# A change to a kernel

A Trainium2 kernel in Tile for eight cores. Each change is traced through the code before it is run; then its result is given, and at the end why.

## The inputs

From the reference program:

~~~python
kernel_name = 'mk_conv_seq_d1_conv_nhwc256_r2_4ada1e'
~~~

The reference program's inputs, by name, type and shape, before any split over the cores:

~~~text
x: bfloat16 [16, 32, 32, 128]
L0_conv_ln_gamma: bfloat16 [128]
L0_conv_ln_beta: bfloat16 [128]
L0_conv_mlp_w1: bfloat16 [32, 4]
L0_conv_mlp_b1: bfloat16 [32]
L0_conv_mlp_w2: bfloat16 [4, 32]
L0_conv_mlp_b2: bfloat16 [4]
L0_conv_in_w: bfloat16 [256, 128]
L0_conv_in_b: bfloat16 [256]
L0_conv_gru_wih_f: bfloat16 [384, 256]
L0_conv_gru_whh_f: bfloat16 [384, 128]
L0_conv_gru_bih_f: bfloat16 [384]
L0_conv_gru_bhh_f: bfloat16 [384]
L0_conv_gru_wih_b: bfloat16 [384, 256]
L0_conv_gru_whh_b: bfloat16 [384, 128]
L0_conv_gru_bih_b: bfloat16 [384]
L0_conv_gru_bhh_b: bfloat16 [384]
L0_conv_out_w: bfloat16 [128, 256]
L0_conv_out_b: bfloat16 [128]
~~~

## The kernel

This version passes the check below.

~~~python
import numpy as np
import ml_dtypes
import concourse.bass as bass
import concourse.tile as tile
from concourse import mybir
from concourse.libnrt import PhysicalAddress, get_dma_mask_from_physical, logical_to_physical_core_id
from contextlib import ExitStack
F32, BF16, F16, I32, I16 = mybir.dt.float32, mybir.dt.bfloat16, mybir.dt.float16, mybir.dt.int32, mybir.dt.int16
AF = mybir.ActivationFunctionType
ALU = mybir.AluOpType
AX = mybir.AxisListType.X
L, K, NCH, G = 16, 20, 64, 2
NG = 70
NC = {"f": 64, "b": 65}
DEL = 14
PIECES = {7: (0, [6, 7]), 9: (1, [4, 5, 8, 9]), 11: (2, [2, 3, 10, 11]), 13: (3, [0, 1, 12, 13]), 15: (4, [14, 15])}
PHI = {
    "f": dict(Rx=(-462, 20), Rq=(-399, 146), Ru=(-182, 177), HNx=(-778, -304), HNq=(-530, -31), HNu=(126, 282), Zx=(-192, -346), Zh=(258, 543), Nx=(828, 909), NI=(990, 1325), r=(-513, -609), z=(261, -404), n=(763, 589), t=(-1384, -1154), q=(-1146, -944), u=(-653, -217), h=(-269, 401)),
    "b": dict(Rx=(20, 286), Rq=(35, 304), Ru=(134, 514), HNx=(-303, 82), HNq=(209, 535), HNu=(338, 573), Zx=(601, -109), Zh=(663, 598), Nx=(1069, 1157), NI=(1136, 1489), r=(-374, -483), z=(470, 335), n=(836, 638), t=(-1347, -1140), q=(-996, -900), u=(-364, 112), h=(347, 427)),
    "o": dict(om0=(400, 1664), om1=(1186, 716), oe0=(800, 694), oe1=(1586, 551)),
}
NEEDS = {
    "Rq": [("Rx", 0), ("q", -1)], "Ru": [("Rq", 0), ("Rx", 0), ("u", -1)], "HNq": [("HNx", 0), ("q", -1)],
    "HNu": [("HNq", 0), ("HNx", 0), ("u", -1)], "Zh": [("Zx", 0), ("h", -1)], "NI": [("Nx", 0), ("t", 0)],
    "r": [("Ru", 0), ("Rx", 0)], "z": [("Zh", 0), ("Zx", 0)], "n": [("NI", 0)], "t": [("HNu", 0), ("HNx", 0), ("r", 0)],
    "q": [("z", 0), ("h", -1)], "u": [("z", 0), ("n", 0)], "h": [("u", 0), ("q", 0)],
    "Rx": [("n", -1)], "Nx": [("r", 0)], "Zx": [("z", -1)], "HNx": [("t", -1)],
}
def input_shard_spec():
    return {"x": (("core_a", "core_b", "hbm"), None, None, None)}
def _consts():
    p = np.arange(128)
    i, row, half = p % 2, p // 4, (p // 2) % 2
    srow = np.zeros((128, 32), np.float32)
    srow[p, row] = 1
    edge = np.zeros((128, 32), np.float32)
    for r in range(1, 31):
        edge[row == r + 1, r] = 1
        edge[row == r - 1, r] = -1
    mask = np.zeros((128, 2, 2, 16), np.float32)
    mask[p, i, half, :] = 1
    R = np.zeros((32, 34), np.float32)
    src = np.clip((np.arange(32, dtype=np.float32) + 0.5) * np.float32(34 / 32) - 0.5, 0, 33)
    i0 = np.floor(src).astype(int)
    i1 = np.minimum(i0 + 1, 33)
    w = src - i0
    R[np.arange(32), i0] += 1 - w
    R[np.arange(32), i1] += w
    P = np.zeros((34, 32), np.float32)
    P[np.arange(1, 33), np.arange(32)] = 1
    P[0, 1] = 1
    P[33, 30] = 1
    AT = np.zeros((128, 32), np.float32)
    AT[:32] = (R @ P).T
    wv = np.full(32, 3.0, np.float32)
    wv[[0, 31]] = 2
    W = np.zeros((128, 32), np.float32)
    W[:32] = np.outer(wv, wv) / 9.0 / 1024.0
    e127 = np.zeros((128, 128), np.float32)
    e127[0, 127] = 1
    pack = np.concatenate([srow, edge, mask.reshape(128, 64), AT, -AT, W], axis=1).astype(np.float32)
    idb = np.concatenate([np.eye(128), e127], axis=1).astype(ml_dtypes.bfloat16)
    return pack, idb
def kernel(tc, ins, outs):
    nc = tc.nc
    x, out = ins["x"], outs[0]
    P = lambda n: ins["L0_conv_" + n]
    pack, idb = _consts()
    packT = nc.inline_tensor(pack, name="c_pack")
    idbT = nc.inline_tensor(idb, name="c_idb")
    V, S, T, GP = nc.vector, nc.scalar, nc.tensor, nc.gpsimd
    PS = bass.MemoryType.PSUM
    fl = lambda ap: ap.rearrange("p a b -> p (a b)")
    with ExitStack() as es:
        per = es.enter_context(tc.tile_pool(name="per", bufs=1))
        wrk = es.enter_context(tc.tile_pool(name="wrk", bufs=3))
        S.preload_act_table(AF.Sqrt)
        xh = per.tile([128, 16, 128], BF16, name="xh")
        xq = x[:, :, :, :].flatten().rearrange("(i c t e) -> i c t e", i=2, c=64, t=16)
        idt = per.tile([128, 256], BF16, name="idt")
        h0_, h1_ = slice(0, 8), slice(8, 16)
        nc.sync.dma_start(out=xh[0:128:2, h0_], in_=xq[0][:, h0_])
        nc.scalar.dma_start(out=xh[1:128:2, h0_], in_=xq[1][:, h0_])
        nc.sync.dma_start(out=idt[:], in_=idbT[:, :])
        nc.scalar.dma_start(out=xh[1:128:2, h1_], in_=xq[1][:, h1_])
        nc.sync.dma_start(out=xh[0:128:2, h1_], in_=xq[0][:, h1_])
        wih, whh, brow = {}, {}, {}
        for d in "fb":
            wih[d] = per.tile([128, 3, 256], BF16, name="wih" + d)
            whh[d] = per.tile([128, 3, 128], BF16, name="whh" + d)
            brow[d] = per.tile([1, 768], BF16, name="brow" + d)
        inw = per.tile([128, 2, 128], BF16, name="inw")
        oww = per.tile([128, 256], BF16, name="oww")
        identb, e127 = idt[:, 0:128], idt[0:1, 128:256]
        cp = per.tile([128, 224], F32, name="cp")
        gcol = per.tile([128, 1], BF16, name="gcol")
        gb = per.tile([128, 2, 128], BF16, name="gb")
        inb = per.tile([128, 2], BF16, name="inb")
        w1 = per.tile([32, 32, 4], BF16, name="w1")
        b1 = per.tile([1, 32], BF16, name="b1")
        w2 = per.tile([32, 4], BF16, name="w2")
        b2 = per.tile([1, 4], BF16, name="b2")
        ob = per.tile([128, 128], BF16, name="ob")
        row = lambda n: P(n)[:].rearrange("(a k) -> a k", a=1)
        with nc.allow_non_contiguous_dma(reason="small parameter rows"):
            GP.dma_start(out=gcol[:], in_=P("ln_gamma")[:].rearrange("(p k) -> p k", k=1))
            nc.scalar.dma_start(out=wih["f"][:], in_=P("gru_wih_f")[:, :].rearrange("(k p) d -> p k d", p=128))
            nc.sync.dma_start(out=wih["b"][:], in_=P("gru_wih_b")[:, :].rearrange("(k p) d -> p k d", p=128))
            nc.sync.dma_start(out=inw[:], in_=P("in_w")[:, :].rearrange("(k p) c -> p k c", p=128))
            GP.dma_start(out=gb[:, 0, :], in_=P("ln_gamma")[:].partition_broadcast(128))
            GP.dma_start(out=gb[:, 1, :], in_=P("ln_beta")[:].partition_broadcast(128))
            GP.dma_start(out=cp[:], in_=packT[:, :])
            for d in "fb":
                nc.sync.dma_start(out=brow[d][:, 0:384], in_=row("gru_bih_" + d))
                nc.sync.dma_start(out=brow[d][:, 384:768], in_=row("gru_bhh_" + d))
            GP.dma_start(out=inb[:], in_=P("in_b")[:].rearrange("(k p) -> p k", p=128))
            GP.dma_start(out=w1[:].rearrange("p a b -> p (a b)"), in_=P("mlp_w1")[:, :].flatten().partition_broadcast(32))
            GP.dma_start(out=w2[:], in_=P("mlp_w2")[:, :].rearrange("a b -> b a"))
            GP.dma_start(out=b2[:], in_=row("mlp_b2"))
            GP.dma_start(out=b1[:], in_=row("mlp_b1"))
            nc.sync.dma_start(out=whh["f"][:], in_=P("gru_whh_f")[:, :].rearrange("(k p) d -> p k d", p=128))
            nc.sync.dma_start(out=whh["b"][:], in_=P("gru_whh_b")[:, :].rearrange("(k p) d -> p k d", p=128))
            nc.sync.dma_start(out=oww[:], in_=P("out_w")[:, :])
            GP.dma_start(out=ob[:], in_=P("out_b")[:].partition_broadcast(128))
        srow, edge, msk = cp[:, 0:32], cp[:, 32:64], cp[:, 64:128].rearrange("p (a b) -> p a b", a=4)
        AT, nAT, Wt = cp[0:32, 128:160], cp[0:32, 160:192], cp[0:32, 192:224]
        WxT, WhT, WhN, wT = {}, {}, {}, {}
        for d in "fb":
            wT[d] = per.tile([128, 2, 384], F16, name="wT" + d)
            WxT[d] = per.tile([128, 512], F16, name="WxT" + d)
            WhT[d] = per.tile([128, 384], F16, name="WhT" + d)
            WhN[d] = per.tile([128, 256], F16, name="WhN" + d)
        sb = lambda nm, shp, dt=F32: per.tile(shp, dt, name=nm)
        WoT = sb("WoT", [128, 2, 128], F16)
        ident16 = sb("ident16", [128, 128], F16)
        ones = sb("ones", [1, 128])
        o32 = sb("o32", [32, 128])
        dgx = sb("dgx", [128, 2, 32])
        xT = sb("xT", [128, 16, 64, G], F16)
        xD = sb("xD", [128, 16, 64, G], F16)
        xS = sb("xS", [128, 16, NG, G], F16)
        xnh = sb("xnh", [128, 16, 128], F16)
        xr = sb("xr", [128, 16, 128], BF16)
        V.memset(xnh[:, :, 127:128], 1.0)
        V.memset(ones[:], 1.0)
        onesb = sb("onesb", [1, 128], BF16)
        V.memset(onesb[:], 1.0)
        V.memset(o32[:], 1.0)
        V.memset(dgx[:], 0.0)
        V.memset(xS[:, :, 0:2, :], 0.0)
        V.memset(xS[:, :, 66:NG, :], 0.0)
        E = mybir.EngineType
        flag = sb("flag", [128, G], I16)
        def mkD(t, n=1, step=1, e=V):
            sl = bass.ds(t, n, step=step) if n > 1 else slice(t, t + 1)
            src_ = xT[:].rearrange("p a (r l h) i -> p l h a r i", r=2, l=16, h=2)[:, sl].bitcast(I32)
            e.tensor_tensor(
                xD[:, sl].rearrange("p l (h a r) i -> p l h a r i", h=2, a=16).bitcast(I32),
                src_, xT[:, sl].rearrange("p l (h a r) i -> p l h a r i", h=2, a=16).bitcast(I32), ALU.bitwise_xor)
        def select(t, n=1, step=1, e=V):
            sl = bass.ds(t, n, step=step) if n > 1 else slice(t, t + 1)
            e.scalar_tensor_tensor(
                xS[:, sl, 2:66, :].bitcast(I32), xD[:, sl].bitcast(I32), flag[:].bitcast(I32), xT[:, sl].bitcast(I32),
                ALU.bitwise_and, ALU.bitwise_xor)
        with tc.tile_pool(name="pp", bufs=3, space=PS) as pp, tc.tile_pool(name="pt", bufs=3, space=PS) as pt, tc.tile_pool(name="pg", bufs=2, space=PS) as pg, tc.manual_schedule(engines={E.PE, E.Activation, E.DVE}):
            X = sb("X", [128, 2, 128])
            X16 = sb("X16", [128, 2, 128], F16)
            xb2 = sb("xb2", [128, 2])
            junk = sb("junk", [128, 128])
            for k2 in range(2):
                GP.tensor_tensor(X[:, k2, :], inw[:, k2, :], gb[:, 0, :], ALU.mult)
                GP.tensor_scalar(X16[:, k2, 0:127], X[:, k2, 0:127], X[:, k2, 127:128], None, ALU.subtract)
            w1c = sb("w1c", [32, 3, 32])
            w2d = sb("w2d", [32, 1, 3])
            b2d = sb("b2d", [1, 1, 3])
            w1h = sb("w1h", [32, 32])
            def small():
                GP.tensor_scalar(w1h[:], w1[:, :, 2], 0.5, None, ALU.mult)
                for q in range(2):
                    GP.tensor_tensor(w1c[:, q, :], w1h[:], w1[:, :, q], ALU.add)
                GP.tensor_copy(w1c[:, 2, :], w1[:, :, 3])
                for src_, dst_, np_ in ((w2, w2d, 32), (b2, b2d, 1)):
                    GP.tensor_tensor(dst_[:, 0, 0:1], src_[:, 1:2], src_[:, 0:1], ALU.subtract)
                    GP.tensor_tensor(dst_[:, 0, 1:3], src_[:, 1:2].to_broadcast([np_, 2]), src_[:, 2:4], ALU.subtract)
            gs_ps = pg.tile([128, 16, 1], F32, name="gs_ps", tag="pg")
            def raw(b):
                ps = pt.tile([128, 4, 128], F32, name="psr", tag="pt")
                for j in range(4):
                    T.matmul(ps[:, j, :], xh[:, b * 4 + j, :], identb, start=True, stop=True)
                S.copy(xr[:, b * 4 : b * 4 + 4, :], ps[:])
            def gam(b):
                for t in range(b * 4, b * 4 + 4):
                    T.matmul(gs_ps[:, t, :], xr[:, t, :], gcol[:], start=True, stop=True)
            pst = {}
            def wtr(d, k2):
                ps = pp.tile([128, 512], F32, name="ps", tag="pp")
                for k3 in range(3):
                    T.matmul(ps[:, k3 * 128 : k3 * 128 + 128], wih[d][:, k3, k2 * 128 : k2 * 128 + 128], identb, start=True, stop=True)
                pst[d, k2] = ps
            def wev(d, k2):
                S.copy(wT[d][:, k2, :], pst[d, k2][:, 0:384])
            def htr(d):
                ps = pt.tile([128, 512], F32, name="ps", tag="pt")
                for k3 in range(3):
                    T.matmul(ps[:, k3 * 128 : k3 * 128 + 128], whh[d][:, k3, :], identb, start=True, stop=True)
                di = "fb".index(d)
                T.matmul(ps[:, 384:512], oww[:, di * 128 : di * 128 + 128], identb, start=True, stop=True)
                pst[d, "h"] = ps
            def hev(d):
                S.copy(WhT[d][:], pst[d, "h"][:, 0:384])
                S.copy(WoT[:, "fb".index(d), :], pst[d, "h"][:, 384:512])
            def wxb(d):
                ps = pp.tile([128, 512], F32, name="ps", tag="pp")
                br = brow[d]
                T.matmul(ps[:, 0:384], e127, br[:, 0:384], start=True, stop=False)
                T.matmul(ps[:, 0:256], e127, br[:, 384:640], start=False, stop=False)
                T.matmul(ps[:, 384:512], e127, br[:, 640:768], start=False, stop=False)
                pst[d, "x"] = ps
            def wxm(d):
                ps = pst[d, "x"]
                T.matmul(ps[:, 0:384], X16[:, 0, :], wT[d][:, 0, :], start=False, stop=False)
                T.matmul(ps[:, 0:384], X16[:, 1, :], wT[d][:, 1, :], start=False, stop=True)
            def wxe(d):
                S.copy(WxT[d][:], pst[d, "x"][:])
            for b in range(4):
                raw(b)
            st = sb("st", [128, 16, 6])
            for t in range(16):
                V.bn_stats(st[:, t, :], xh[:, t, :])
            wtr("f", 0)
            wtr("f", 1)
            for b in range(4):
                gam(b)
            wtr("b", 0)
            wev("f", 0)
            wev("f", 1)
            wtr("b", 1)
            s2, df, vs, rstd, nmr = (sb(n, [128, 16]) for n in ("s2", "df", "vs", "rstd", "nmr"))
            V.tensor_tensor(df[:], st[:, :, 1], st[:, :, 4], ALU.subtract)
            V.tensor_tensor(vs[:], st[:, :, 2], st[:, :, 5], ALU.add)
            V.tensor_tensor(s2[:], st[:, :, 1], st[:, :, 4], ALU.add)
            V.scalar_tensor_tensor(df[:], df[:], 0.25, df[:], ALU.mult, ALU.mult)
            V.tensor_scalar(vs[:], vs[:], 1.0 / 128, 1e-5, ALU.mult, ALU.add)
            V.tensor_tensor(vs[:], vs[:], df[:], ALU.add)
            S.activation(rstd[:], vs[:], AF.Sqrt)
            S.preload_act_table(AF.Sigmoid)
            gsum = sb("gsum", [128, 1])
            V.tensor_reduce(gsum[:], gb[:, 0, :], AX, ALU.add)
            V.tensor_scalar(gsum[:], gsum[:], -0.5, None, ALU.mult)
            V.tensor_copy(ident16[:], identb)
            wev("b", 0)
            wev("b", 1)
            wxb("f")
            V.reciprocal(rstd[:], rstd[:])
            gray = sb("gray", [128, 16])
            V.scalar_tensor_tensor(gray[:], s2[:], gsum[:], gs_ps[:, :, 0], ALU.mult, ALU.add)
            V.scalar_tensor_tensor(nmr[:], s2[:], -0.5, rstd[:], ALU.mult, ALU.mult)
            V.scalar_tensor_tensor(gray[:], gray[:], 1.0 / 128, rstd[:], ALU.mult, ALU.mult)
            gx = sb("gx", [128, 4, 16])
            V.tensor_tensor(gx[:], msk, gray[:].rearrange("p (a b) -> p a b", a=1).to_broadcast([128, 4, 16]), ALU.mult)
            gxi = gx[:].rearrange("p (i h) t -> p i (h t)", i=2)
            V.tensor_tensor(dgx[:, :, 1:31], gxi[:, :, 2:32], gxi[:, :, 0:30], ALU.subtract)
            def norm(t, e):
                if e == "a":
                    S.activation(xnh[:, t, 0:127], xh[:, t, 0:127], AF.Identity, bias=nmr[:, t : t + 1], scale=rstd[:, t : t + 1])
                else:
                    (V if e == "v" else GP).tensor_scalar(xnh[:, t, 0:127], xh[:, t, 0:127], rstd[:, t : t + 1], nmr[:, t : t + 1], ALU.mult, ALU.add)
            psx = {}
            def tr(b):
                psx[b] = pt.tile([128, 4, 128], F32, name="psx", tag="pt")
                for j in range(4):
                    T.matmul(psx[b][:, j, :], xnh[:, b * 4 + j, :], ident16[:], start=True, stop=True)
            def ev(b, e):
                o_ = xT[:, b * 4 : b * 4 + 4].rearrange("p a c i -> p a (c i)")
                if e == "a":
                    S.copy(o_, psx[b][:])
                else:
                    V.tensor_copy(o_, psx[b][:])
            D_ps = pg.tile([32, 2, 2, 32], F32, name="D_ps", tag="pg")
            for i in range(2):
                T.matmul(D_ps[:, 1, i, :], gxi[:, i, :], edge, start=True, stop=True)
            T.matmul(D_ps[:, 0, :, :], srow, dgx[:], start=True, stop=True)
            D = sb("D", [32, 2, 2, 32])
            S.activation(D[:], D_ps[:], AF.Abs)
            small()
            for t in (12, 13, 14, 15, 10, 11):
                norm(t, "p")
            for t in (4, 5):
                norm(t, "a")
            for t in (0, 1, 2, 3):
                norm(t, "v")
            for k2 in range(2):
                V.tensor_tensor_reduce(junk[:], inw[:, k2, :], gb[:, 1, :], 1.0, 0.0, ALU.mult, ALU.add, xb2[:, k2 : k2 + 1])
            norm(6, "v")
            V.tensor_tensor(X16[:, :, 127], xb2[:], inb[:], ALU.add)
            G_ps = pg.tile([32, 6, 32], F32, name="G_ps", tag="pg")
            T.matmul(G_ps[:, 0:2, :], AT, D[:, 0, :, :], start=True, stop=True)
            for i in range(2):
                T.matmul(G_ps[:, 2 + i, :], D[:, 1, i, :], AT, start=True, stop=True)
            for i in range(2):
                T.matmul(G_ps[:, 4 + i, :], AT, D[:, 0, i, :], start=True, stop=False)
                T.matmul(G_ps[:, 4 + i, :], D[:, 1, i, :], nAT, start=False, stop=True)
            tr(0)
            wxb("b")
            ev(0, "a")
            Gw = sb("Gw", [32, 6, 32])
            V.tensor_tensor(Gw[:], G_ps[:], Wt.rearrange("p (a b) -> p a b", a=1).to_broadcast([32, 6, 32]), ALU.mult)
            norm(7, "v")
            Ssc = sb("Ssc", [32, 6])
            V.tensor_reduce(Ssc[:], Gw[:], AX, ALU.add, apply_absolute_value=True)
            norm(8, "v")
            norm(9, "v")
            h1_ps = pg.tile([32, G], F32, name="h1_ps", tag="pg")
            T.matmul(h1_ps[:], b1[:], onesb[:, 0:2], start=True, stop=False)
            tr(1)
            ev(1, "a")
            for q in range(3):
                T.matmul(h1_ps[:], w1c[:, q, :], Ssc[:, 2 * q : 2 * q + 2], start=False, stop=(q == 2))
            lg_ps = pg.tile([128, G, 3], F32, name="lg_ps", tag="pg")
            T.matmul(lg_ps[:], ones[:], b2d[:].to_broadcast([1, 2, 3]), start=True, stop=False)
            wxm("f")
            tr(3)
            h1e = sb("h1e", [32, G, 3])
            V.scalar_tensor_tensor(h1e[:], h1_ps[:].rearrange("p (a b) -> p a b", b=1).to_broadcast([32, 2, 3]), 0.0, w2d[:].to_broadcast([32, 2, 3]), ALU.max, ALU.mult)
            T.matmul(lg_ps[:], o32[:], h1e[:], start=False, stop=True)
            tr(2)
            ev(2, "a")
            ev(3, "v")
            wxm("b")
            wxe("f")
            wxe("b")
            htr("f")
            htr("b")
            hev("f")
            hev("b")
            lgt = sb("lgt", [128, G])
            lgm = sb("lgm", [128, G])
            V.tensor_scalar(lgt[:], lg_ps[:, :, 0], 0.0, -1.0, ALU.is_gt, ALU.mult)
            V.tensor_reduce(lgm[:], lg_ps[:, :, 1:3], AX, ALU.min)
            V.scalar_tensor_tensor(flag[:], lgm[:], 0.0, lgt[:], ALU.is_ge, ALU.mult)
            mkD(1, 2, 11)
            select(1, 2, 11)
            fb, nfb = sb("fb", [128, 1, 2], F16), sb("nfb", [128, 1, 2], F16)
            GP.tensor_scalar(fb[:, 0, :], flag[:], -1.0, None, ALU.mult)
            GP.tensor_scalar(nfb[:, 0, :], flag[:], 1.0, None, ALU.add)
            for t in (14, 15, 11, 2, 10, 3, 9, 4, 8, 5, 7, 6):
                tv = wrk.tile([128, 64, 2], F16, name="tv")
                th = wrk.tile([128, 64, 2], F16, name="th")
                GP.tensor_tensor(th[:], xT[:, t], nfb[:].to_broadcast([128, 64, 2]), ALU.mult)
                GP.tensor_tensor(tv[:].rearrange("p (h a r) i -> p h a r i", h=2, a=16),
                    xT[:].rearrange("p a (r l h) i -> p l h a r i", r=2, l=16, h=2)[:, t],
                    fb[:].rearrange("p (x y z) i -> p x y z i", x=1, y=1).to_broadcast([128, 2, 16, 2, 2]), ALU.mult)
                lastsel = GP.tensor_tensor(xS[:, t, 2:66, :], th[:], tv[:], ALU.add)
        def xsend():
            for arm in tc.SwitchCoreId([mybir.EngineType.Pool], n=128):
                rank = arm.logical % 8
                me = logical_to_physical_core_id(arm.logical, arm.node_id_4, trn_type="TRN2")
                dst = logical_to_physical_core_id(arm.logical - rank, arm.node_id_4, trn_type="TRN2")
                pa_ = PhysicalAddress.from_phys(dst, node_id=arm.node_id_4)
                kw = dict(remote_sem=cc.sems[5], pid=pa_.pnc, routing_id=pa_.rid, dma_engine_mask=get_dma_mask_from_physical(me, dst))
                cc.remote_dma(xha[:, rank, :], xh[:].rearrange("p a b -> p (a b)"), **kw)
                cc.remote_dma(xSa[:, rank, :], xS[:].rearrange("p a b i -> p (a b i)"), **kw)
        def send(pc, ts):
            for arm in tc.SwitchCoreId([mybir.EngineType.Pool, mybir.EngineType.SP], n=128):
                rank = arm.logical % 8
                me = logical_to_physical_core_id(arm.logical, arm.node_id_4, trn_type="TRN2")
                dst = logical_to_physical_core_id(arm.logical - rank, arm.node_id_4, trn_type="TRN2")
                mask = get_dma_mask_from_physical(me, dst)
                pa = PhysicalAddress.from_phys(dst, node_id=arm.node_id_4)
                cc.remote_dma(
                    epc[pc][:, rank, :], ypc[pc][:], remote_sem=cc.sems[pc],
                    pid=pa.pnc, routing_id=pa.rid, dma_engine_mask=mask,
                )
                if rank == 0:
                    inc = sum(
                        bin(get_dma_mask_from_physical(logical_to_physical_core_id(arm.logical + r, arm.node_id_4, trn_type="TRN2"), dst)).count("1")
                        for r in range(8)
                    )
                    cc.wait_inc(cc.sems[pc], inc, acquire=[epc[pc][:]])
                    if pc == 4:
                        cc.wait_inc(cc.sems[5], 2 * inc, acquire=[xha[:], xSa[:]])
                    e = epc[pc][:, :, 0 : PN[pc] * 128].rearrange("p r (t c) -> p r t c", c=128)
                    for i in range(2):
                        for q in range(0, len(ts), 2):
                            nc.sync.dma_start(out=orow[i, :, :, ts[q] : ts[q] + 2, :], in_=e[i:128:2, :, q : q + 2, :])
        H = {d: per.tile([128, 16, 2 * NC[d]], F16, name="H" + d) for d in "fb"}
        PN = [2, 4, 4, 4, 2]
        PW = [256, 512, 512, 512, 258]
        ypc = [per.tile([128, PW[q]], BF16, name="ypc%d" % q) for q in range(5)]
        epc = [per.tile([128, 8, PW[q]], BF16, name="epc%d" % q) for q in range(5)]
        xha = per.tile([128, 8, 16 * 128], BF16, name="xha")
        xSa = per.tile([128, 8, 16 * NG * G], F16, name="xSa")
        HS = {d: per.tile([128, 2 * NC[d]], F16, name="HS" + d) for d in "fb"}
        dif = per.tile([128, 254], F16, name="dif")
        GP.memset(epc[4][:, :, 256:258], 0.0)
        xb = per.tile([128, 16, 128], F32, name="xb")
        orow = out[:, :, :, :].flatten().rearrange("(r i c t e) -> i c r t e", r=8, i=2, c=64, t=16)
        ccs = ExitStack()
        cc = ccs.enter_context(tc.collective(replica_groups=[list(range(8))], shared_outs=[e[:] for e in epc] + [xha[:], xSa[:]], sems=6))
        pa = ccs.enter_context(tc.tile_pool(name="pa", bufs=1, space=PS, reuse_waits="tile"))
        st_ = {}
        OFF = {"R": 0, "Z": 128, "N": 256, "HN": 384}
        WOFF = {"R": 0, "Z": 128, "HN": 256}
        hz = {}
        def xs(d, k):
            blk, t = divmod(k - K if d == "f" else DEL - 1 - (k - K), 16)
            return xS[:, t, 2 + blk : 2 + blk + NC[d], :].rearrange("p c i -> p (c i)")
        def mmx(g, d, k):
            if k >= K + L:
                return
            ti = pa.tile([128, 2 * NC["b"]], F32, name=g + d, tag=("RN" if g in ("R", "N") else g) + d)[:, 0 : 2 * NC[d]]
            st_.setdefault((d, k), {})[g] = ti
            T.matmul(ti, WxT[d][:, OFF[g] : OFF[g] + 128], xs(d, k), start=True, stop=(k == 0 and g != "N"))
        def mmq(g, d, k):
            if 1 < k < K + L:
                o_ = 0 if g == "R" else 128
                T.matmul(st_[d, k][g], WhN[d][:, o_ : o_ + 128], st_[d, k - 1]["q"][:], start=False, stop=False)
        def mmu(g, d, k):
            if 0 < k < K + L:
                T.matmul(st_[d, k][g], WhT[d][:, WOFF[g] : WOFF[g] + 128], st_[d, k - 1]["u"], start=False, stop=True)
        def mmh(d, k):
            if 0 < k < K + L:
                T.matmul(st_[d, k]["Z"], WhT[d][:, 128:256], st_[d, k - 1]["h"], start=False, stop=True)
        def new(nm, d, k):
            ti = wrk.tile([128, 2 * NC[d]], F16, name=nm + d)
            st_[d, k][nm] = ti[:]
            return ti[:]
        def hdst(d, k):
            if k == K - 1:
                st_[d, k]["h"] = HS[d][:]
                return HS[d][:]
            if k < K:
                return new("h", d, k)
            t = (k - K if d == "f" else DEL - 1 - (k - K)) % 16
            st_[d, k]["h"] = H[d][:, t, :]
            return st_[d, k]["h"]
        def a_r(d, k):
            S.activation(new("r", d, k), st_[d, k]["R"], AF.Sigmoid)
        def a_z(d, k):
            S.activation(new("z1", d, k), st_[d, k]["Z"], AF.Sigmoid, scale=-1.0)
        def v_t(d, k):
            V.tensor_tensor(new("tt", d, k), st_[d, k]["HN"], st_[d, k]["r"], ALU.mult)
        def mmi(d, k):
            T.matmul(st_[d, k]["N"], ident16[:], st_[d, k]["tt"], start=False, stop=True)
        def a_n(d, k):
            S.activation(new("n", d, k), st_[d, k]["N"], AF.Tanh)
        def v_q(d, k):
            if k > 0:
                V.scalar_tensor_tensor(new("q", d, k), st_[d, k]["z1"], 1.0, st_[d, k - 1]["h"], ALU.subtract, ALU.mult)
        def v_u(d, k):
            V.tensor_tensor(hdst(d, 0) if k == 0 else new("u", d, k), st_[d, k]["z1"], st_[d, k]["n"], ALU.mult)
            if k == 0:
                st_[d, 0]["u"] = st_[d, 0]["h"]
        def v_h(d, k):
            if k > 0:
                V.tensor_tensor(hdst(d, k), st_[d, k]["u"], st_[d, k]["q"], ALU.subtract)
        TS = {j: (13 - j, j) for j in range(7, 14)}
        TS[15] = (14, 15)
        PC = {j: PIECES[j | 1] for j in TS}
        pys, evs = {}, []
        def op_mm(j, n):
            t = TS[j][n]
            cb = 1 if t >= DEL else 0
            py = pa.tile([128, 2 * NC["b"]], F32, name="py", tag="py%d" % n)[:, 0:128]
            pys[j, n] = py
            if j == 15:
                T.matmul(py, identb, xh[:, t, :], start=True, stop=False)
                T.matmul(py, onesb[:], ob[0:1, :], start=False, stop=False)
            T.matmul(py, H["f"][:, t, :], WoT[:, 0, :], start=j < 15, stop=False)
            T.matmul(py, H["b"][:, t, 2 * cb : 2 * cb + 128], WoT[:, 1, :], start=False, stop=True)
        def op_ev(j, n):
            t = TS[j][n]
            pc, ts = PC[j]
            dst = ypc[pc][:, ts.index(t) * 128 : ts.index(t) * 128 + 128]
            if j < 14:
                yf = wrk.tile([128, 128], F32, name="yf")
                S.copy(yf[:], pys[j, n])
                GP.tensor_tensor(dst, yf[:], xb[:, t, :], ALU.add)
            else:
                S.copy(dst, pys[j, n])
            evs.append(j)
            if evs.count(j) == 2 and j in PIECES:
                send(pc, ts)
        with tc.manual_schedule(engines={E.PE, E.Activation, E.DVE}):
            FN = {
                "Rx": lambda d, k: mmx("R", d, k), "Rq": lambda d, k: mmq("R", d, k), "Ru": lambda d, k: mmu("R", d, k),
                "HNx": lambda d, k: mmx("HN", d, k), "HNq": lambda d, k: mmq("HN", d, k), "HNu": lambda d, k: mmu("HN", d, k),
                "Zx": lambda d, k: mmx("Z", d, k), "Zh": mmh, "Nx": lambda d, k: mmx("N", d, k), "NI": mmi,
                "r": a_r, "z": a_z, "n": a_n, "t": v_t, "q": v_q, "u": v_u, "h": v_h,
            }
            queues = {"P": [], "A": [], "V": []}
            for k in range(K + L):
                jp = k - K - 1
                w = int(K + 7 < k)
                for d in "fb":
                    for n, ph in PHI[d].items():
                        queues["V" if n in "tquh" else "A" if n in "rzn" else "P"].append((ph[w] + 1785 * k, n, d, k))
                if jp in TS:
                    for n, ph in PHI["o"].items():
                        queues["P" if n[1] == "m" else "A"].append((ph[w] + 1785 * k, n, "o", k))
            for q in queues.values():
                q.sort(reverse=True)
            done = set()
            def ok(n, d, k):
                if n[:2] == "om":
                    return all((h, d_, k - 1) in done for h in "h" for d_ in "fb")
                if n[:2] == "oe":
                    return ("om" + n[2], "o", k) in done
                return all(k + dk < 0 or (m, d, k + dk) in done for m, dk in NEEDS[n])
            def emit(n, d, k):
                if d == "o":
                    (op_mm if n[1] == "m" else op_ev)(k - K - 1, int(n[2]))
                    return
                if (n, d, k) == ("r", "f", 14):
                    xsend()
                if (n, d) == ("r", "f") and 8 <= k < 22:
                    xi_ = GP.tensor_tensor(xb[:, k - 8, :], xh[:, k - 8, :], ob[:], ALU.add)
                    tc.add_manual_dep(xi_.ins, lastsel.ins.name, mybir.DependencyInfo(mybir.DependencyClass.NoSync, mybir.DependencyReason.DATA), reason="after the selects")
                if (n, d, k) == ("t", "f", 0):
                    mkD(0, 2, 13)
                    select(0, 2, 13)
                FN[n](d, k)
                if n == "z" and (d, k) in (("f", 0), ("b", 1)):
                    S.mul(WhN[d][:].rearrange("p (a b) -> p a b", a=2), WhT[d][:].rearrange("p (a b) -> p a b", a=3)[:, 0:3:2, :], -1.0)
            while any(queues.values()):
                moved = False
                for q in queues.values():
                    while q and ok(*q[-1][1:]):
                        key = q.pop()[1:]
                        emit(*key)
                        done.add(key)
                        moved = True
                assert moved
            op_mm(15, 0)
            op_mm(15, 1)
            V.tensor_tensor(dif[:, 0:126], HS["f"][:, 2:128], H["f"][:, 15, 0:126], ALU.subtract)
            V.tensor_tensor(dif[:, 126:254], HS["b"][:, 0:128], H["b"][:, DEL % 16, 2:130], ALU.subtract)
            V.tensor_reduce(ypc[4][:, 256:258], dif[:].rearrange("p (a b) -> p a b", a=2), AX, ALU.max, apply_absolute_value=True)
            op_ev(15, 0)
            op_ev(15, 1)
        ccs.close()
        gt = sb("gt", [128, 1], F16)
        dmx = sb("dmx", [128, 1])
        one16 = sb("one16", [128, 1], F16)
        cnt = sb("cnt", [1, 1], I32)
        GP.memset(one16[:], 1.0)
        V.tensor_reduce(dmx[:], epc[4][:, :, 256:258], mybir.AxisListType.XY, ALU.max)
        V.tensor_scalar(gt[:], dmx[:], 2.0**-7, None, ALU.is_gt)
        with tc.tile_pool(name="pf", bufs=1, space=PS) as pf:
            cps = pf.tile([1, 1], F32, name="cps")
            T.matmul(cps[:], gt[:], one16[:], start=True, stop=True)
            V.tensor_copy(cnt[:], cps[:])
        bad = nc.values_load(cnt[:], min_val=0, max_val=128)
        with tc.If(bad > 0):
            with tc.tile_pool(name="fb", bufs=1) as fbp, tc.tile_pool(name="fw", bufs=2) as fw:
                hb_at = [(q, n) for q in (1, 2, 3, 0, 4) for n in range(PN[q])]
                eb = [epc[q][:, :, 0 : PN[q] * 128].bitcast(F16).rearrange("p r (t c i) -> p t r c i", t=PN[q], i=2) for q in range(5)]
                hc = {d: fbp.tile([128, 16, 16], F16, name="hc" + d) for d in "fb"}
                xc = {d: fbp.tile([128, 16, 8, 2], F16, name="xc" + d) for d in "fb"}
                xv = xSa[:].rearrange("p r (t c i) -> p t r c i", t=16, c=NG)
                for d in "fb":
                    V.memset(hc[d][:], 0.0)
                for d in "bf":
                    with tc.tile_pool(name="fp" + d, bufs=2, space=PS) as fp, tc.For_i(0, 64, 1) as cv:
                        ci = cv if d == "f" else 63 - cv
                        V.tensor_copy(xc[d][:], xv[:, :, :, bass.ds(ci + 2, 1), :].rearrange("p t r c i -> p t r (c i)"))
                        for t in range(16) if d == "f" else range(15, -1, -1):
                            hp = hc[d][:, (t - 1 if d == "f" else t + 1) % 16, :]
                            xi = xc[d][:, t].rearrange("p r i -> p (r i)")
                            ps_ = {g: fp.tile([128, 16], F32, name="fp" + g + d)[:] for g in ("R", "Z", "N", "HN")}
                            w_ = {n: fw.tile([128, 16], F16, name="fw" + n + d)[:] for n in ("r", "z", "t", "n", "e")}
                            for g in ("R", "Z", "HN"):
                                T.matmul(ps_[g], WxT[d][:, OFF[g] : OFF[g] + 128], xi, start=True, stop=False)
                                T.matmul(ps_[g], WhT[d][:, WOFF[g] : WOFF[g] + 128], hp, start=False, stop=True)
                            S.activation(w_["r"], ps_["R"], AF.Sigmoid)
                            S.activation(w_["z"], ps_["Z"], AF.Sigmoid, scale=-1.0)
                            V.tensor_tensor(w_["t"], ps_["HN"], w_["r"], ALU.mult)
                            T.matmul(ps_["N"], WxT[d][:, 256:384], xi, start=True, stop=False)
                            T.matmul(ps_["N"], ident16[:], w_["t"], start=False, stop=True)
                            S.activation(w_["n"], ps_["N"], AF.Tanh)
                            V.tensor_tensor(w_["e"], w_["n"], hp, ALU.subtract)
                            V.tensor_tensor(w_["e"], w_["e"], w_["z"], ALU.mult)
                            V.tensor_tensor(hc[d][:, t, :], w_["e"], hp, ALU.add)
                        if d == "f":
                            V.tensor_copy(xv[:, :, :, bass.ds(ci + 2, 1), :].rearrange("p t r c i -> p t r (c i)"), hc[d][:].rearrange("p t (r i) -> p t r i", i=2))
                        else:
                            for t, (q, n) in enumerate(hb_at):
                                V.tensor_copy(eb[q][:, n, :, bass.ds(ci, 1), :].rearrange("p r c i -> p r (c i)"), hc[d][:, t, :].rearrange("p (r i) -> p r i", i=2))
                with tc.tile_pool(name="fo", bufs=2, space=PS) as fo:
                    for r in range(8):
                        yo = fw.tile([128, 16, 128], BF16, name="yo")
                        for t in range(16):
                            py = fo.tile([128, 128], F32, name="fpy")
                            q, n = hb_at[t]
                            T.matmul(py[:], xSa[:, r, t * NG * G + 4 : t * NG * G + 132], WoT[:, 0, :], start=True, stop=False)
                            T.matmul(py[:], epc[q][:, r, n * 128 : n * 128 + 128].bitcast(F16), WoT[:, 1, :], start=False, stop=True)
                            yx = fw.tile([128, 128], F32, name="yx")
                            V.tensor_tensor(yx[:], xha[:, r, t * 128 : t * 128 + 128], ob[:], ALU.add)
                            V.tensor_tensor(yo[:, t, :], py[:], yx[:], ALU.add)
                        for i in range(2):
                            nc.sync.dma_start(out=orow[i, :, r], in_=yo[i:128:2])
~~~

## The check

Each version is built for the chip and then run in the instruction-level simulator with its race detector on. The run must end, and the outputs must be finite and agree with the reference within bounds. A version can fail by a data race, a semaphore race, a deadlock, NaN or inf, wrong values, a read of memory that it has not written, or a refusal by the build. The simulator fills memory that was never written with NaN and refuses most reads of bytes that still belong to an earlier tile. Tile gives a tile its slot at its first write; tiles of one tag take their slots in the order in which the code first writes them, while other ready work may be reordered; a deadlock over slots is found when the kernel is built.

## Change 1, to the kernel above

~~~diff
--- before.py
+++ after.py
@@ -222,6 +222,13 @@
                 T.matmul(ps[:, 0:384], X16[:, 1, :], wT[d][:, 1, :], start=False, stop=True)
             def wxe(d):
                 S.copy(WxT[d][:], pst[d, "x"][:])
+            zero = sb("zero", [128, 512], BF16)
+            V.memset(zero[:], 0.0)
+            def warm(n, w):
+                ps = pp.tile([128, 512], F32, name="ps", tag="pp")
+                for _ in range(n):
+                    T.matmul(ps[:, 0:w], zero[:, 0:128], zero[:, 0:w], start=True, stop=True)
+            warm(7, 512)
             for b in range(4):
                 raw(b)
             st = sb("st", [128, 16, 6])
@@ -248,8 +255,6 @@
             V.tensor_reduce(gsum[:], gb[:, 0, :], AX, ALU.add)
             V.tensor_scalar(gsum[:], gsum[:], -0.5, None, ALU.mult)
             V.tensor_copy(ident16[:], identb)
-            wev("b", 0)
-            wev("b", 1)
             wxb("f")
             V.reciprocal(rstd[:], rstd[:])
             gray = sb("gray", [128, 16])
@@ -277,15 +282,17 @@
                 else:
                     V.tensor_copy(o_, psx[b][:])
             D_ps = pg.tile([32, 2, 2, 32], F32, name="D_ps", tag="pg")
+            for _ in range(4):
+                T.matmul(D_ps[:], zero[:, 0:32], zero[:, 0:128], start=True, stop=True)
             for i in range(2):
                 T.matmul(D_ps[:, 1, i, :], gxi[:, i, :], edge, start=True, stop=True)
             T.matmul(D_ps[:, 0, :, :], srow, dgx[:], start=True, stop=True)
             D = sb("D", [32, 2, 2, 32])
             S.activation(D[:], D_ps[:], AF.Abs)
             small()
-            for t in (12, 13, 14, 15, 10, 11):
+            for t in (12, 13, 14, 15):
                 norm(t, "p")
-            for t in (4, 5):
+            for t in (4, 5, 10, 11):
                 norm(t, "a")
             for t in (0, 1, 2, 3):
                 norm(t, "v")
@@ -293,6 +300,8 @@
                 V.tensor_tensor_reduce(junk[:], inw[:, k2, :], gb[:, 1, :], 1.0, 0.0, ALU.mult, ALU.add, xb2[:, k2 : k2 + 1])
             norm(6, "v")
             V.tensor_tensor(X16[:, :, 127], xb2[:], inb[:], ALU.add)
+            norm(7, "v")
+            norm(8, "v")
             G_ps = pg.tile([32, 6, 32], F32, name="G_ps", tag="pg")
             T.matmul(G_ps[:, 0:2, :], AT, D[:, 0, :, :], start=True, stop=True)
             for i in range(2):
@@ -301,43 +310,43 @@
                 T.matmul(G_ps[:, 4 + i, :], AT, D[:, 0, i, :], start=True, stop=False)
                 T.matmul(G_ps[:, 4 + i, :], D[:, 1, i, :], nAT, start=False, stop=True)
             tr(0)
-            wxb("b")
             ev(0, "a")
             Gw = sb("Gw", [32, 6, 32])
             V.tensor_tensor(Gw[:], G_ps[:], Wt.rearrange("p (a b) -> p a b", a=1).to_broadcast([32, 6, 32]), ALU.mult)
-            norm(7, "v")
+            norm(9, "v")
             Ssc = sb("Ssc", [32, 6])
             V.tensor_reduce(Ssc[:], Gw[:], AX, ALU.add, apply_absolute_value=True)
-            norm(8, "v")
-            norm(9, "v")
             h1_ps = pg.tile([32, G], F32, name="h1_ps", tag="pg")
             T.matmul(h1_ps[:], b1[:], onesb[:, 0:2], start=True, stop=False)
             tr(1)
-            ev(1, "a")
+            wxm("f")
+            wxe("f")
+            ev(1, "v")
+            lg_ps = pg.tile([128, G, 3], F32, name="lg_ps", tag="pg")
+            T.matmul(lg_ps[:], ones[:], b2d[:].to_broadcast([1, 2, 3]), start=True, stop=False)
+            tr(2)
+            ev(2, "a")
             for q in range(3):
                 T.matmul(h1_ps[:], w1c[:, q, :], Ssc[:, 2 * q : 2 * q + 2], start=False, stop=(q == 2))
-            lg_ps = pg.tile([128, G, 3], F32, name="lg_ps", tag="pg")
-            T.matmul(lg_ps[:], ones[:], b2d[:].to_broadcast([1, 2, 3]), start=True, stop=False)
-            wxm("f")
             tr(3)
             h1e = sb("h1e", [32, G, 3])
             V.scalar_tensor_tensor(h1e[:], h1_ps[:].rearrange("p (a b) -> p a b", b=1).to_broadcast([32, 2, 3]), 0.0, w2d[:].to_broadcast([32, 2, 3]), ALU.max, ALU.mult)
             T.matmul(lg_ps[:], o32[:], h1e[:], start=False, stop=True)
-            tr(2)
-            ev(2, "a")
             ev(3, "v")
+            lgt = sb("lgt", [128, G])
+            lgm = sb("lgm", [128, G])
+            V.tensor_scalar(lgt[:], lg_ps[:, :, 0], 0.0, -1.0, ALU.is_gt, ALU.mult)
+            V.tensor_reduce(lgm[:], lg_ps[:, :, 1:3], AX, ALU.min)
+            V.scalar_tensor_tensor(flag[:], lgm[:], 0.0, lgt[:], ALU.is_ge, ALU.mult)
+            wev("b", 0)
+            wev("b", 1)
+            wxb("b")
             wxm("b")
-            wxe("f")
             wxe("b")
             htr("f")
             htr("b")
             hev("f")
             hev("b")
-            lgt = sb("lgt", [128, G])
-            lgm = sb("lgm", [128, G])
-            V.tensor_scalar(lgt[:], lg_ps[:, :, 0], 0.0, -1.0, ALU.is_gt, ALU.mult)
-            V.tensor_reduce(lgm[:], lg_ps[:, :, 1:3], AX, ALU.min)
-            V.scalar_tensor_tensor(flag[:], lgm[:], 0.0, lgt[:], ALU.is_ge, ALU.mult)
             mkD(1, 2, 11)
             select(1, 2, 11)
             fb, nfb = sb("fb", [128, 1, 2], F16), sb("nfb", [128, 1, 2], F16)
~~~

### Trace

1. The diff in order.
   - New `zero` [128,512] BF16 with a DVE memset; `warm(7, 512)` writes one `pp` PSUM tile before `raw`.
   - `wev("b", 0)` and `wev("b", 1)` leave their early place.
   - Four zero matmuls go into `D_ps` (tag `pg`) before its real ones.
   - `norm` of 10 and 11 moves from GpSimd to ScalarE.
   - `norm` 7 and 8 move ahead of `G_ps`; `norm` 9 goes after `Gw`.
   - `wxb("b")` leaves the place after `tr(0)`; `wxm("f")`, `wxe("f")` move behind `tr(1)`; `ev(1)` goes to DVE; `lg_ps`, `tr(2)` and `ev(2, "a")` move ahead of the `h1_ps` accumulation.
   - `lgt`, `lgm` and `flag` move up; `wev("b", ...)`, `wxb("b")` and `wxm("b")` follow them; tag `pt` is touched by the `tr` order.

2. Who writes `zero` before it is read? `V.memset(zero[:], 0.0)` covers all 512 columns on all partitions, ahead of `warm(7, 512)`. The memset has only dependency-free memsets before it on DVE, so PE's wait ends. `zero[:, 0:128]` as stationary gives M=128 and `zero[:, 0:w]` gives 512 columns: 2048 bytes of fp32, exactly one bank. The Trainium skill's PSUM page allows one bank per matmul output. Growth is 1 KiB per partition of SBUF. The large tiles (`xSa` 35840, `xha` 32768, `epc` 32800, `ypc` 4100, six activation tiles near 24960, `xb` 8192, `H` 8256) and the weights come to about 165 thousand bytes; the small tiles, `wrk` and the fallback pools bring it to about 202 thousand, against about 208 KiB (about 212,800 bytes). The extra kilobyte fits.

3. Does the `pp` tag, with 3 slots, still turn over? First writes run: warm, f0, f1, b0, b1, xf, xb.
   - warm takes slot 0, f0 slot 1, f1 slot 2.
   - b0 needs a slot. warm's only accessors are PE matmuls, already earlier on PE, so slot 0 is free without any evacuation.
   - b1 needs f0's slot: `wev("f", 0)` sits on ScalarE after the four `raw` copies, with no dependence on b1. Slot 1.
   - xf (`wxb("f")`) needs f1's slot: `wev("f", 1)` is next on ScalarE. Slot 2.
   - b0, b1 and xf are now all live. Moving `wxb("b")` matters here: in its old place it would have needed a fourth slot. Its new place follows `wxe("f")`, `wev("b", 0)` and `wev("b", 1)` in the text.
   No first write waits on something that stands behind it on its own engine.

4. Does ScalarE's program order close a cycle with PE? ScalarE: raw copies, `wev` f, Sqrt, Abs of `D_ps`, norms 4, 5, 10, 11, `ev(0)`, `wxe("f")`, `ev(2)`, `wev` b, `wxe("b")`, `hev`. PE: warm, raw, `wtr` f, `gam`, `wtr` b, `wxb("f")`, `D_ps`, `G_ps`, `tr(0)`, first `h1_ps`, `tr(1)`, `wxm("f")`, first `lg_ps`, `tr(2)`, three `h1_ps`, `tr(3)`, last `lg_ps`, `wxb("b")`, `wxm("b")`, `htr`. `wxe("f")` waits for `wxm("f")`, which waits for `tr(1)`, whose inputs are norms 4, 5 (ScalarE, earlier) and 6, 7 (DVE). `ev(2)` waits for `tr(2)`, which needs 10, 11 (ScalarE, earlier) and 8, 9. `wxm("b")` waits for `wev` b, after `ev(2)`, already fed. Each wait points backwards.

5. And DVE? Order: `gray`, `dgx`, norms 0–3, the two reductions, norm 6, X16 column 127, norms 7, 8, `Gw`, norm 9, `Ssc`, `ev(1)`, `h1e`, `ev(3)`, flags. `Gw` needs `G_ps`, issued on PE ahead of `tr(0)` and depending on `D` alone. `tr(2)` needs norm 9, which needs only `Gw` before it. `ev(1)` needs `tr(1)`, satisfied by norm 7. `h1e` needs the three `h1_ps` matmuls, which need `Ssc` and `tr(2)` ahead of them; both are behind DVE's earlier work. `ev(3)` needs `tr(3)`, whose norms 12–15 are on GpSimd. No loop appears.

6. Tag `pt`, 3 slots: raw0, raw1, raw2, raw3 (after raw0's copy), tr0, tr1, tr2 (after raw3's copy), tr3 after `ev(0)`, `htr("f")` after `ev(1)`, `htr("b")` after `ev(2)`. `ev(0)` is ahead of `wxe("f")` on ScalarE, so `tr(3)` is reachable; `ev(1)` is ahead of `h1e` on DVE. The new sequence tr1, tr2, tr3 matches the textual order of first writes.

7. Tag `pg`, 2 slots: `gs_ps`, `D_ps`, `G_ps` (after `gray`), `h1_ps` (after Abs), `lg_ps` (after `Gw`). The new zero matmuls make the first write of `D_ps` earlier, but `gs_ps` holds only one of the two slots, so the other is free. `h1_ps` and `lg_ps` are both open at once, in different banks, so `first_mm` of one cannot clear the other.

8. Do the zero matmuls spoil `D_ps`? Output `D_ps[:]` is [32,2,2,32], 128 columns; stationary `zero[:, 0:32]` gives 32 partitions, moving `zero[:, 0:128]` gives 128 columns. The element counts agree, though the output is a four-dimensional view and the moving operand two-dimensional; the printed lines do not show whether a builder compares views. The real matmuls each use `start=True` and overwrite all four blocks, in issue order on PE. Nothing accumulates there, and zeros cannot remain.

9. Accumulation of `wxb("f")` across the delay: its `start=True` clears its bank, columns 384:512 are first written by `start=False` with cleared bits, then `wxm("f")` adds. The bank stays `pst["f", "x"]`'s until `wxe("f")`. X16 column 127 is written on DVE before norm 7, and columns 0:127 by GpSimd; both are tracked before `wxm("f")`.

10. Moved reads: `wT["b"]` is written by `wev` just ahead of `wxm("b")`, with no earlier reader. `flag` is formed after the last `lg_ps` matmul and before `mkD(1, 2, 11)`. Norms 10 and 11 on ScalarE read `rstd` and `nmr`, written on DVE well before; both are [128,1] operands, which ScalarE accepts.

11. Weighing: no cycle over slots, no unwritten read, and no unordered bank access follows from the steps. The riskiest new access is the third live `pp` tile while `b0` and `b1` wait; it closes because `wxb("b")` now stands after `wev("b", 0)` and `wxe("f")`. The residual doubt is the view mismatch in step 8. The forecast is a pass.

Verdict before the run: it passes the check (chance of passing: 88 in 100).

### Result

The version passed the check.

## Why change 1 passed

A near version deadlocked:

~~~text
concourse.bass_interp.DeadlockException: Deadlock detected!
Tile ps_302 (needed by I-303, InstMatmult from kernel.py::230) is waiting for a slot of tag 'pp' of pool 'pp' (bufs=3); all of that tag's slots are held by ps_271, ps_277, ps_298.
If the tiles on a line above must be live at the same time, raise bufs= for their tag or give some of them another tag.
Core 0, ins I-304, InstMatmult from kernel.py::230 deadlocked waiting for instruction I-303, InstMatmult from kernel.py::230 to start in instruction I-304
Core 0, ins I-314, InstMatmult from kernel.py::287 deadlocked waiting for instruction I-304, InstMatmult from kernel.py::230 to start in instruction I-314
[cut]
~~~

From that version to this one (the hunks that bear on the fault; 2 others are left out):

~~~diff
--- before.py
+++ after.py
@@ -257,5 +257,4 @@
             V.tensor_copy(ident16[:], identb)
             wxb("f")
-            warm(2, 256)
             V.reciprocal(rstd[:], rstd[:])
             gray = sb("gray", [128, 16])
@@ -284,4 +283,6 @@
                     V.tensor_copy(o_, psx[b][:])
             D_ps = pg.tile([32, 2, 2, 32], F32, name="D_ps", tag="pg")
+            for _ in range(4):
+                T.matmul(D_ps[:], zero[:, 0:32], zero[:, 0:128], start=True, stop=True)
             for i in range(2):
                 T.matmul(D_ps[:, 1, i, :], gxi[:, i, :], edge, start=True, stop=True)
@@ -289,6 +290,4 @@
             D = sb("D", [32, 2, 2, 32])
             S.activation(D[:], D_ps[:], AF.Abs)
-            wev("b", 0)
-            wev("b", 1)
             small()
             for t in (12, 13, 14, 15):
~~~

The weak place is tag `pp`, which has three slots. With the early `wev("b", 0)` and `wev("b", 1)` gone, the two tiles from `wtr("b", ...)` and the one from `wxb("f")` are live together. No fourth `pp` tile may be first written until ScalarE reads one of them. Here the next one is `wxb("b")`, which stands after `wxe("f")` and both `wev("b", ...)`, and everything those need stands earlier on PE. The extra zero matmuls in between write `D_ps[:]`, a `pg` tile, and take no `pp` slot.

The near version had `warm(2, 256)` right after `wxb("f")`. The message says `ps_302` waits for a `pp` slot while `ps_271`, `ps_277` and `ps_298` hold all three. Tiles of a tag are first written in code order, so these are the three tiles named above. I-314 waits behind I-304 and I-303; the message puts it at line 287, which by the hunk header is the first `D_ps` matmul line of that version. In that version `wev("b", 0)` followed `S.activation(D[:], D_ps[:], AF.Abs)` on ScalarE, so the release waited for `D_ps`, which waited on PE behind `warm`. That is a cycle.

The rule is from the message: a first write waits until a slot of its tag is free.

On a chip. No chip run of this version is shown, and a pass in the simulator leaves that open.

The trace in hindsight. Step 3 decided it: it counted three live `pp` tiles and placed `wxb("b")` after their evacuations. Steps 4 and 5 showed that those evacuations are reachable.

Step 5 is false where it says `G_ps` is "depending on `D` alone": its matmuls also read `AT` and `nAT`, slices of `cp` loaded by DMA, and its slot waits for `gray` to release `gs_ps`. Neither makes a cycle.

In step 2 the listed tiles recount to 146916 bytes; the weights, `wrk` and fallback pools were estimated, not added up. The pass settles that the total fits. It also settles the view doubt of step 8: a two-dimensional moving operand into `D_ps[:]` is accepted.

To carry over. When a change delays evacuations or adds filler matmuls, count the live tiles of each PSUM tag at every first write. Then check that the evacuation which frees a slot does not wait for work behind that write on the same engine.
